# A change to a kernel

A Trainium2 kernel in raw Bass. Each change is traced through the code before it is run; then its result is given, and at the end why.

## The inputs

From the reference program:

~~~python
kernel_name = 'mk_metaformer_d4_conv_nhwc768_r4_90e6b5'
~~~

The reference program's inputs, by name, type and shape:

~~~text
x: float32 [1, 16, 16, 192]
L0_conv_wq: float32 [12, 16, 192]
L0_conv_bq: float32 [12, 16]
L0_conv_wk: float32 [12, 16, 192]
L0_conv_bk: float32 [12, 16]
L0_conv_wv: float32 [12, 16, 192]
L0_conv_bv: float32 [12, 16]
L0_conv_rel_pos_h: float32 [31, 16]
L0_conv_rel_pos_w: float32 [31, 16]
L0_conv_proj_w: float32 [192, 192]
L0_conv_proj_b: float32 [192]
L0_ffn_Wg: float32 [192, 8]
L0_ffn_W1: float32 [8, 192, 768]
L0_ffn_b1: float32 [8, 768]
L0_ffn_W2: float32 [8, 768, 192]
L0_ffn_b2: float32 [8, 192]
L1_conv_qkv_w: float32 [192, 576]
L1_conv_qkv_b: float32 [576]
L1_conv_proj_w: float32 [192, 192]
L1_conv_proj_b: float32 [192]
L1_conv_rel_pos_h: float32 [63, 16]
L1_conv_rel_pos_w: float32 [63, 16]
L1_ffn_Wr: float32 [192, 8]
L1_ffn_br: float32 [8]
L1_ffn_Wfc: float32 [8, 192, 768]
L1_ffn_bfc: float32 [8, 768]
L1_ffn_Wproj: float32 [8, 768, 192]
L1_ffn_bproj: float32 [8, 192]
L2_conv_qkv_w: float32 [192, 576]
L2_conv_qkv_b: float32 [576]
L2_conv_proj_w: float32 [192, 192]
L2_conv_proj_b: float32 [192]
L2_conv_rel_pos_h: float32 [63, 16]
L2_conv_rel_pos_w: float32 [63, 16]
L2_ffn_ln1_w: float32 [192]
L2_ffn_ln2_w: float32 [192]
L2_ffn_c_attn_w: float32 [576, 192]
L2_ffn_c_proj_w: float32 [192, 192]
L2_ffn_w_g: float32 [8, 192]
L2_ffn_c_fc: float32 [8, 192, 768]
L2_ffn_c_proj_e: float32 [8, 768, 192]
L3_conv_gate_w: float32 [8, 192]
L3_conv_w1: float32 [8, 768, 192]
L3_conv_b1: float32 [8, 768]
L3_conv_w2: float32 [8, 192, 768]
L3_conv_b2: float32 [8, 192]
L3_conv_ws1: float32 [768, 192]
L3_conv_bs1: float32 [768]
L3_conv_ws2: float32 [192, 768]
L3_conv_bs2: float32 [192]
L3_ffn_Wg_s: float32 [1, 192, 384]
L3_ffn_Wu_s: float32 [1, 192, 384]
L3_ffn_Wd_s: float32 [1, 384, 192]
L3_ffn_Wg_r: float32 [8, 192, 384]
L3_ffn_Wu_r: float32 [8, 192, 384]
L3_ffn_Wd_r: float32 [8, 384, 192]
L3_ffn_W_router: float32 [192, 8]
L3_ffn_expert_bias: float32 [8]
~~~

## The kernel

This version passes the check below. Parts that the changes do not touch are left out, as marked.

~~~python
from contextlib import ExitStack
import concourse.bass as bass
from concourse import mybir
F32 = mybir.dt.float32
F32R = mybir.dt.float32r
U32 = mybir.dt.uint32
ALU = mybir.AluOpType
ACT = mybir.ActivationFunctionType
AX = mybir.AxisListType
P = 128
SIDE = 16
T = SIDE * SIDE
TT = T // P
C = 192
KC = 2
CH = C // KC
CR = C - P
NH = 12
HD = C // NH
SLOT = 64
PAIRS = NH // 2
GROUPS = NH // 4
REL = 2 * SIDE - 1
RELS = 2 * REL
RELW = RELS * NH
RELH = RELW // KC
E = 8
HB = 3
CAP = 64
NEG = -3.0e38
CONST = {}
# ... lines 32 to 36 left out
CONST_W = _at
ATTN = (dict(rel=True, eps=1e-6), dict(rel=True, eps=1e-6), dict(rel=True, eps=1e-6), dict(rel=False, eps=1e-5))
MOE = (
# ... lines 40 to 45 left out
BASE = [sum(m["n"] for m in MOE[:i] if not m["cap"]) for i in range(len(MOE) + 1)]
EP = E // 2
SHIFT = (0, 0, 0, 0, 1)
USED = ((0, 0), (4, 4), (8, 8), (9, 9), (14, 13))
FUNC = {"relu": ACT.Relu, "gelu_tanh": ACT.Gelu_apprx_tanh, "gelu": ACT.Gelu, "glu": ACT.Silu}
BLOCKS = (("attn", 0), ("moe", 0), ("attn", 1), ("moe", 1), ("attn", 2), ("attn", 3), ("moe", 2), ("moe", 3), ("moe", 4))
LN_WEIGHT = {("attn", 3): 0, ("moe", 2): 1}
def metaformer_kernel(nc, a, out):
    ctx = ExitStack()
    with ctx:
        def sb(name, shape, dt=F32):
            return ctx.enter_context(nc.sbuf_tensor(name, shape, dt))
        def sem(name):
            return ctx.enter_context(nc.semaphore(name))
# ... lines 60 to 68 left out
        xT = sb("xT", [P, KC, T])
        consts = sb("consts", [P, CONST_W])
        ident = consts[:, CONST["ident"]]
        wqkv = sb("wqkv", [CH, 4, KC, 3 * C])
        wproj = sb("wproj", [P, 4, GROUPS, C])
        bqkv = sb("bqkv", [P, 3, 3 * C])
        bproj = sb("bproj", [P, 3, C])
        bq4 = sb("bq4", [P, 3, C])
        bq_col = sb("bq_col", [CH, 3, KC])
        reltab = sb("reltab", [CH, 3, RELH])
        qTs = sb("qTs", [CH, KC, T])
        relall = sb("relall", [P, TT, RELS, NH])
        rel = sb("rel", [P, TT, 2, SIDE, NH])
        q_st = sb("q_st", [P, TT, NH, SLOT])
        k_st = sb("k_st", [P, TT, NH, SLOT])
        v_st = sb("v_st", [P, TT, NH, 32])
        qT = sb("qT", [P, PAIRS, T])
        kT = sb("kT", [P, PAIRS, 2, T])
        hplace = sb("hplace", [P, 768])
        yplace = sb("yplace", [P, C])
        nmax = sb("nmax", [P, 2, TT, 2])
        rsum = sb("rsum", [P, 2, TT, 2])
        rinv = sb("rinv", [P, 2, TT, 2])
        probs = sb("probs", [P, 2, TT, 2, T])
        pT = sb("pT", [P, 2, TT, 2, T])
        oT = sb("oT", [P, GROUPS, T])
        w1 = [sb(f"w1_{s}", [P, KC * 768]) for s in range(4)]
        w2 = [sb(f"w2_{s}", [P, 2 * HB * C]) for s in range(4)]
        w1 += [wqkv[:, :, :, :].rearrange("p i c n -> p (i c n)")[:, k * KC * 768:(k + 1) * KC * 768] for k in range(2)]
        w2 += [wproj[:, :, :, :].rearrange("p i g n -> p (i g n)")[:, 0:2 * HB * C],
               bqkv[:, :, :].rearrange("p i n -> p (i n)")[:, 0:2 * HB * C]]
        w1 += [kT[:, :, :, :].rearrange("p a h t -> p (a h t)")[:, k * KC * 768:(k + 1) * KC * 768] for k in range(2)]
        w2 += [qT[:, :, :].rearrange("p a t -> p (a t)")[:, 0:2 * HB * C],
               relall[:, :, :, :].rearrange("p t r n -> p (t r n)")[:, 0:2 * HB * C]]
        wr = sb("wr", [P, 5, KC, E])
        rbias = sb("rbias", [P, 2, TT, E])
        b1 = sb("b1", [P, 3, 9 * 2 * HB])
        b2 = sb("b2", [9, 3, C])
        lnw = sb("lnw", [CH, 2, KC])
        w1_hi, w1_lo = sb("w1_hi", [P, KC, 768], F32R), sb("w1_lo", [P, KC, 768], F32R)
        xT_hi, xT_lo = sb("xT_hi", [P, KC, T], F32R), sb("xT_lo", [P, T], F32R)
# ... lines 110 to 126 left out
        comb = probs[:, 1].rearrange("p t h k -> p t (h k)")
        combT = pT[:, 0].rearrange("p t h k -> p (t h) k")
        xdT = pT[0:CH, 1].rearrange("p t h k -> p t (h k)")
        hplaceT = hid[:, 0:HB, :].rearrange("p c t -> p (c t)")
        scratch = nc.dram_tensor("rel_scratch", [3, T, RELW], F32, kind="Internal").ap()
        bank = [ctx.enter_context(nc.psum_tensor(f"bank{i}", [P, 512], F32)) for i in range(8)]
        B_QT0, B_QK, B_REL, B_V = 0, (1, 2), (3, 4, 5, 6), 7
        B_KT, B_QT = (0, 1, 2), (3, 4, 5)
        B_S, B_PT, B_O, B_PROJ = ((6, 7), (0, 1)), (2, 3), (4, 5, 4), (6, 7)
        B_H, B_Y, B_R, B_B2 = (0, 1, 2), (3, 4), 5, 6
        B_LN, B_WARM = (7, 6), 0
        B_XD, B_HP, B_HT, B_YP, B_SUM = (0, 1), ((0, 1), (2, 3)), (5, 6), 7, 4
        x_in, c_in = sem("x_in"), sem("consts_in")
        aw_in = [sem(f"attn_weights_in{i}") for i in range(4)]
        mw_in = [sem(f"moe_small_in{i}") for i in range(5)]
        w1_in = [sem(f"expert_w1_in{s}") for s in range(8)]
        w2_in = [sem(f"expert_w2_in{s}") for s in range(8)]
        rel_out = [sem(f"rel_to_dram{t}") for t in range(TT)]
        rel_in = [sem(f"rel_from_dram{t}") for t in range(TT)]
        y_out = sem("result_out")
        dve_own, pool_own = sem("dve_own"), sem("pool_own")
        pool_ready = sem("pool_constants_ready")
        kst_ready = sem("k_onehots_ready")
        var_ready, rstd_ready, xn_ready = sem("var_ready"), sem("rstd_ready"), sem("xn_ready")
        xT_psum, xT_act, xT_dve = sem("xT_psum"), sem("xT_act"), sem("xT_dve")
        qTs_psum, qTs_ready = sem("qTs_psum"), sem("qTs_ready")
        qk_psum, k_ready = sem("qk_psum"), sem("k_ready")
        rel_psum, rel_dve, rel_act = sem("rel_psum"), sem("rel_copied_dve"), sem("rel_copied_act")
        q_ready, q_rel_ready, q_clear = sem("q_ready"), sem("q_rel_ready"), sem("q_rel_cleared")
        kw_psum, kw_act, kw_dve = sem("keys_w_psum"), sem("keys_w_act"), sem("keys_w_dve")
        v_psum, v_ready = sem("v_psum"), sem("v_ready")
        kT_psum, kT_dve, kT_act = sem("kT_psum"), sem("kT_dve"), sem("kT_act")
        qT_psum, qT_dve, qT_act = sem("qT_psum"), sem("qT_dve"), sem("qT_act")
        s_psum, nmax_ready, exp_ready = sem("scores_psum"), sem("nmax_ready"), sem("exp_ready")
        rinv_ready, p_ready, p_ready_dve = sem("rinv_ready"), sem("probs_ready"), sem("probs_ready_dve")
        pT_psum, pT_dve, pT_act = sem("pT_psum"), sem("pT_dve"), sem("pT_act")
        o_psum, o_ready = sem("o_psum"), sem("o_ready")
        proj_psum = sem("proj_psum")
# ... lines 165 to 175 left out
        hpT_psum, hpT_act, hpT_dve = sem("pair_hiddenT_psum"), sem("pair_hiddenT_act"), sem("pair_hiddenT_dve")
        yp_psum, yp_ready, sum_psum = sem("pair_out_psum"), sem("pair_out_ready"), sem("sum_psum")
        y_psum, acc_done = sem("expert_out_psum"), sem("expert_out_added")
        def w1_cols(w, b):
            w = w[:, :] if len(w.shape) == 2 else w[:, :, :].rearrange("p k n -> p (k n)")
            return w.rearrange("p (k n) -> p k n", k=KC)[:, :, b * 2 * P:(b + 1) * 2 * P]
        def ln_bank(t, rows):
            return bank[B_LN[t]][0:rows, 0:KC * P].rearrange("p (k n) -> p k n", k=KC)
        def keys_of(n, t):
            return (t + 1) * P if n == 3 else T
        def scores_bank(n, p, t):
            return bank[B_S[p % 2][t]][:, :].rearrange("p (h k) -> p h k", h=2)[:, :, 0:keys_of(n, t)]
        def split_count(m):
            return m + 1 if m < 2 else m
        def rel_ap(i, t, along):
            step_h, step_w = SIDE * RELW, RELW
            if along == 0:
                first_at, step_h = t * (SIDE // TT) * NH, step_h + NH
            else:
                first_at, step_w = REL * NH, step_w + NH
            return bass.AP(scratch.tensor, i * T * RELW + t * P * RELW + first_at,
                           [[step_h, SIDE // TT], [step_w, SIDE], [1, SIDE * NH]])
        def sides(n):
            return 1 if n == 0 else 2
        def rel_copies(n, t):
            return sum(TT * sides(i) for i in range(n)) + (t + 1) * sides(n)
        def kw_bank(i, row):
            return bank[B_REL[i]][row:row + SIDE, 0:3 * P].rearrange("p (a k) -> p a k", a=3)
        def kw_rows(i, head):
            row = head * SLOT + HD + SIDE
            return kT[row:row + SIDE, 3 * (i // 2):3 * (i // 2) + 3, head, (i % 2) * P:(i % 2 + 1) * P]
        block = ctx.enter_context(nc.Block())
        @block.sync
        def _(sp):
            def load_expert(m, j, i):
                e = 2 * j + i
                s = e if m == 2 else (i + SHIFT[m]) % 2
                first = isinstance(j, int) and j == 0
                last = 2 * j + BASE[m] + i - 1
                two_slots = s < 2 and not (first and m in (0, 3))
                if s in (4, 5):
                    sp.wait_ge(qk_psum, 3 * TT)
                elif s in (6, 7):
                    sp.wait_ge(s_psum, len(ATTN) * PAIRS * TT)
                elif m == 3 and first:
                    sp.wait_ge(yp_psum, 1)
                elif two_slots:
# ... lines 223 to 230 left out
            def load_attn(i):
                sp.dma_start(wqkv[:, i], a[f"A{i}_wqkv"]).then_inc(aw_in[i], 16)
                sp.dma_start(wproj[:, i], a[f"A{i}_wproj"]).then_inc(aw_in[i], 16)
                if ATTN[i]["rel"]:
                    sp.dma_start(bq_col[:, i], a[f"A{i}_bq"]).then_inc(aw_in[i], 16)
                    sp.dma_start(reltab[:, i], a[f"A{i}_reltab"]).then_inc(aw_in[i], 16)
                    sp.dma_start(bqkv[:, i], a[f"A{i}_bqkv"].partition_broadcast(P)).then_inc(aw_in[i], 16)
                    sp.dma_start(bproj[:, i], a[f"A{i}_bproj"].partition_broadcast(P)).then_inc(aw_in[i], 16)
            def load_small(m):
                sp.dma_start(wr[0:a[f"M{m}_wr"].shape[0], m], a[f"M{m}_wr"]).then_inc(mw_in[m], 16)
                if MOE[m]["rbias"]:
                    for t in range(TT):
                        sp.dma_start(rbias[:, m // 4, t], a[f"M{m}_rbias"].partition_broadcast(P)).then_inc(mw_in[m], 16)
                if MOE[m]["b"]:
                    n = MOE[m]["n"]
                    k = (0, 1, None, 2)[m]
                    sp.dma_start(b1[:, k, 0:n * 2 * HB], a[f"M{m}_b1"]).then_inc(mw_in[m], 16)
                    sp.dma_start(b2[0:n, k], a[f"M{m}_b2"]).then_inc(mw_in[m], 16)
            sp.dma_start(x[:, :, :], a["x"].rearrange("(t p) c -> p t c", p=P)).then_inc(x_in, 16)
            sp.dma_start(consts[:, :], a["consts"]).then_inc(c_in, 16)
            load_attn(0)
            load_small(0)
# ... lines 253 to 300 left out
        def _(pool):
            own = [0]
            def then(ins):
                own[0] += 1
                ins.then_inc(pool_own, 1)
            def ln(n):
                pool.wait_ge(var_ready, n + 1)
                pool.tensor_tensor(rstd[:, :], var_eps[:, :], minus_half[:, :], ALU.pow).then_inc(rstd_ready, 1)
            pool.memset(minus_half[:, :], -0.5).then_inc(pool_own, 1)
            pool.wait_ge(pool_own, 1)
            ln(0)
            pool.memset(q_st[:, :, :, :], 0.0).then_inc(pool_ready, 1)
            pool.memset(k_st[:, :, :, :], 0.0).then_inc(pool_ready, 1)
            pool.memset(v_st[:, :, :, :], 0.0).then_inc(pool_ready, 1)
            pool.memset(kT[:, :, :, :], 0.0).then_inc(pool_ready, 1)
            pool.memset(gates[:, :, E:E + 1], 1.0).then_inc(pool_ready, 1)
            pool.wait_ge(c_in, 16)
            pool.wait_ge(pool_ready, 2)
            for t in range(TT):
                at = CONST["onehot"].start + t * 2 * SIDE
                oh = consts[:, at:at + 2 * SIDE].unsqueeze(1).broadcast_to([P, NH, 2 * SIDE])
                pool.tensor_copy(k_st[:, t, :, HD:HD + 2 * SIDE], oh).then_inc(kst_ready, 1)
                at = CONST["rowhot"].start + t * SIDE
                oh = consts[:, at:at + SIDE].unsqueeze(1).broadcast_to([P, NH, SIDE])
                pool.tensor_copy(q_st[:, t, :, HD + SIDE:HD + 2 * SIDE], oh).then_inc(kst_ready, 1)
            def attn(n):
                if not ATTN[n]["rel"]:
                    pool.wait_ge(qT_psum, 3 * n)
                    pool.memset(q_st[:, :, :, HD:HD + 2 * SIDE], 0.0).then_inc(q_clear, 1)
                for p in range(PAIRS):
                    g = n * PAIRS + p
                    for t in range(1 if p == 0 else 0, TT):
                        pool.wait_ge(rinv_ready, TT * g + t + 1)
                        keys = keys_of(n, t)
                        pr = probs[:, p % 2, t, :, 0:keys]
                        pool.tensor_tensor(pr, pr, rinv[:, p % 2, t].unsqueeze(2).broadcast_to([P, 2, keys]), ALU.mult)\
                            .then_inc(p_ready, 1)
            nln = 1
            for kind, n in BLOCKS:
                if kind == "attn":
                    if n == 3:
                        ln(nln)
                        nln += 1
                    if n > 0:
                        ln(nln)
                        nln += 1
                    attn(n)
                else:
                    ln(nln)
                    nln += 1
                    if n == 2:
                        pool.wait_ge(gates_ready, n + 1)
                        for t in range(TT):
                            pool.wait_ge(disp_ready, t + 1)
                            pool.tensor_tensor(comb[:, t].rearrange("p (e c) -> p e c", e=E),
                                               disp[:, t].rearrange("p (e c) -> p e c", e=E),
                                               gates[:, t, 0:E].unsqueeze(2).broadcast_to([P, E, CAP]), ALU.mult)\
                                .then_inc(comb_ready, 1)
        @block.scalar
        def _(act):
            def x_transposed(k, weight):
                kind, n = BLOCKS[k]
                split_too = kind == "moe" and not MOE[n]["cap"]
                rows = P if split_too else CH
                for t in range(TT if split_too else 0):
                    act.wait_ge(xT_psum, TT * k + t + 1)
                    act.activation(xT_hi[:, :, t * P:(t + 1) * P], ln_bank(t, P), ACT.Copy).then_inc(xT_hi_ready, 1)
                act.wait_ge(xT_psum, TT * k + 1)
                if split_too:
                    act.wait_ge(xT_lo_ready, TT * (split_count(n) - 1) + 1)
                for c in range(KC if weight is not None else 0):
                    act.wait_ge(mw_in[2], 32)
                    ins = act.activation(xT[0:CH, c, 0:P], ln_bank(0, CH)[:, c], ACT.Copy, scale=lnw[:, weight, c:c + 1])
                if weight is None:
                    ins = act.activation(xT[0:rows, :, 0:P], ln_bank(0, rows), ACT.Copy)
                ins.then_inc(xT_act, 1)
            def attn(n):
                if ATTN[n]["rel"]:
                    for t in range(TT):
                        act.wait_ge(rel_psum, 4 * n + 2 * t + 2)
                        offsets = sides(n) * REL
                        act.activation(relall[:, t, 0:offsets, NH // 2:NH],
                                       bank[B_REL[2 * t + 1]][:, 0:offsets * NH // 2].rearrange("p (r n) -> p r n", n=NH // 2),
                                       ACT.Copy).then_inc(rel_act, 1)
                if n == 0:
                    act.wait_ge(pool_ready, 4)
                    for i in range(4):
                        act.wait_ge(kw_psum, i + 1)
                        act.activation(kw_rows(i, 0), kw_bank(i, HD + SIDE), ACT.Copy).then_inc(kw_act, 1)
                rows = HD + SIDE if n == 0 else SLOT
                for b in range(3):
                    act.wait_ge(kT_psum, 3 * n + b + 1)
                    act.activation(kT[0:rows, 2 * b:2 * b + 2, 0, :],
                                   bank[B_KT[b]][0:rows, :].rearrange("p (a t) -> p a t", a=2), ACT.Copy).then_inc(kT_act, 1)
                for b in (0, 2):
                    act.wait_ge(qT_psum, 3 * n + b + 1)
                    act.activation(qT[:, 2 * b:2 * b + 2, :].rearrange("p a t -> p (a t)"), bank[B_QT[b]][:, :], ACT.Copy).then_inc(qT_act, 1)
                def exps(p):
                    for t in range(TT):
                        act.wait_ge(nmax_ready, 2 * (n * PAIRS + p) + t + 1)
                        for h in range(2):
                            act.activation(probs[:, p % 2, t, h, 0:keys_of(n, t)], scores_bank(n, p, t)[:, h], ACT.Exp, bias=nmax[:, p % 2, t, h:h + 1],
                                           accum_out=rsum[:, p % 2, t, h:h + 1]).then_inc(exp_ready, 1)
                exps(0)
                exps(1)
                for p in range(PAIRS):
                    act.wait_ge(pT_psum, n * PAIRS + p + 1)
                    act.activation(pT[:, p % 2, 0].rearrange("p h t -> p (h t)"), bank[B_PT[0]][:, :], ACT.Copy).then_inc(pT_act, 1)
                    if p + 2 < PAIRS:
                        exps(p + 2)
                    if p % 2:
                        g = p // 2
                        act.wait_ge(o_psum, n * PAIRS + p + 1)
                        act.activation(oT[:, g, :], bank[B_O[g]][:, 0:T], ACT.Copy).then_inc(o_ready, 1)
            def split(m, j, i, b):
                s = (i + SHIFT[m]) % 2
                if b == 0:
                    act.wait_ge(w1_in[s], 16 * (j + USED[m][s] + 1))
                act.activation(w1_cols(w1_hi, b), w1_cols(w1[s], b), ACT.Copy).then_inc(w1_hi_ready, 1)
            def places():
                act.wait_ge(xd_psum, 1)
                act.activation(xdT[:, 0], bank[B_XD[0]][0:CH, :], ACT.Copy, scale=lnw[:, 1, 0:1]).then_inc(xd_act, 1)
                def gelu(ep):
                    for b in range(2):
                        act.wait_ge(hp_psum, 2 * ep + b + 1)
                        if ep and b:
                            act.wait_ge(hpT_psum, 2 * ep)
                        act.activation(hplace[:, b * 384:(b + 1) * 384], bank[B_HP[ep % 2][b]][:, 0:384], ACT.Gelu)\
                            .then_inc(hp_ready, 1)
                gelu(0)
                act.wait_ge(combT_psum, 2)
                act.activation(combT[:, 2:4, :].rearrange("p a t -> p (a t)"), bank[B_HT[1]][:, :], ACT.Copy).then_inc(combT_act, 1)
                for ep in range(EP):
                    act.wait_ge(hpT_psum, 2 * ep + 1)
                    act.activation(hplaceT[:, 0:384], bank[B_HT[0]][:, 0:384], ACT.Copy).then_inc(hpT_act, 1)
                    if ep + 1 < EP:
                        gelu(ep + 1)
            def moe(m, k):
                cfg = MOE[m]
                act.wait_ge(negm_ready, m + 1)
# ... lines 441 to 444 left out
                def expert(j, i, last=False):
                    g = BASE[m] + i
                    for b in range(HB):
                        act.wait_ge(h_psum, 3 * (2 * j + g) + b + 1)
                        if cfg["act"] == "glu":
                            act.activation(silu_g[:, b, :], bank[B_H[b]][:, 0:T], ACT.Silu).then_inc(silu_ready, 1)
                        elif not cfg["b"]:
                            act.activation(hid[:, 2 * b:2 * b + 2, :].rearrange("p c t -> p (c t)"), bank[B_H[b]][:, :],
                                           FUNC[cfg["act"]]).then_inc(h_ready, 1)
                        else:
                            kb = (0, 1, None, 2)[m]
                            for c in range(2):
                                at = (2 * j + i) * 2 * HB + 2 * b + c
                                ins = act.activation(hid[:, 2 * b + c, :], bank[B_H[b]][:, c * T:(c + 1) * T],
                                                     FUNC[cfg["act"]], bias=b1[:, kb, bass.ds(at, 1)])
                            ins.then_inc(h_ready, 1)
                        if not last:
                            split(m, j + i, 1 - i, b)
                if cfg["cap"]:
                    return places()
                expert(0, 0)
                if cfg["b"]:
                    kb = (0, 1, None, 2)[m]
                    act.wait_ge(gT_psum, kb + 1)
                    act.activation(gT[0:cfg["n"], :], bank[B_R][0:cfg["n"], T:2 * T], ACT.Copy).then_inc(gT_ready, 1)
                expert(0, 1)
                with act.Fori(1, (cfg["n"] - 1) // 2) as j:
                    for i in range(2):
                        expert(j, i)
                if cfg["n"] > E:
                    expert(E // 2, 0, last=True)
                else:
                    expert(E // 2 - 1, 0)
                    expert(E // 2 - 1, 1, last=True)
            k = 0
            for kind, n in BLOCKS:
                if kind == "moe" and n != 2:
                    for b in range(HB):
                        split(n, 0, 0, b)
                x_transposed(k, LN_WEIGHT.get((kind, n)))
                if kind == "attn":
                    attn(n)
                else:
                    moe(n, k)
                k += 1
        @block.tensor
        def _(pe):
            def x_transposed(k, n):
                if k == 0:
                    pe.wait_ge(c_in, 16)
                wide = P if BLOCKS[k][0] == "moe" and BLOCKS[k][1] != 2 else CH
                if k:
                    stay_warm(5)
                for t in range(TT):
                    pe.wait_ge(xn_ready, 2 * n + t + 1)
                    for c in range(KC):
                        ins = pe.transpose(bank[B_LN[t]][0:wide, c * P:(c + 1) * P], xn[:, t, c * wide:(c + 1) * wide], ident)
                    ins.then_inc(xT_psum, 1)
            def stay_warm(times, b=B_WARM):
                for _ in range(times):
                    pe.matmul(bank[b][:, 0:2 * P], ident, consts[:, 0:2 * P], start=True, stop=True)
            def attn(n, k):
                pe.wait_ge(aw_in[n], 96 if ATTN[n]["rel"] else 32)
                pe.wait_ge(xT_act, k + 1)
                pe.wait_ge(xT_dve, k + 1)
                if ATTN[n]["rel"]:
                    for h in range(KC):
                        for c in range(KC):
                            ins = pe.matmul(bank[B_QT0][0:CH, h * T:(h + 1) * T], wqkv[:, n, c, h * CH:(h + 1) * CH],
                                            xT[0:CH, c, :], start=(c == 0), stop=(c == KC - 1))
                    ins.then_inc(qTs_psum, 1)
                def values():
                    for t in range(TT):
                        for c in range(KC):
                            ins = pe.matmul(bank[B_V][:, t * C:(t + 1) * C], xT[0:CH, c, t * P:(t + 1) * P],
                                            wqkv[:, n, c, 2 * C:3 * C], start=(c == 0), stop=(c == KC - 1))
                    ins.then_inc(v_psum, 1)
                if ATTN[n]["rel"]:
                    values()
                if ATTN[n]["rel"]:
                    pe.wait_ge(qTs_ready, 2 * (n + 1))
                    for t in range(TT):
                        for h in range(KC):
                            cols = sides(n) * REL * NH // 2
                            pe.matmul(bank[B_REL[2 * t + h]][:, 0:cols], qTs[:, h, t * P:(t + 1) * P], reltab[:, n, 0:cols],
                                      start=True, stop=True).then_inc(rel_psum, 1)
                for t in range(TT):
                    for c in range(KC):
                        ins = pe.matmul(bank[B_QK[t]][:, 0:2 * C], xT[0:CH, c, t * P:(t + 1) * P], wqkv[:, n, c, 0:2 * C],
                                        start=(c == 0), stop=(c == KC - 1))
                    ins.then_inc(qk_psum, 1)
                if not ATTN[n]["rel"]:
                    values()
                if n == 0:
                    pe.wait_ge(rel_dve, TT)
                    pe.wait_ge(rel_act, TT)
                    for i in range(4):
                        half, key_rows = i // 2, range(i % 2 * (SIDE // 2), (i % 2 + 1) * (SIDE // 2))
                        for kh in key_rows:
# ... lines 544 to 546 left out
                            for head in range(2):
                                row = head * SLOT + HD + SIDE
                                at = (kh - key_rows[0]) * SIDE
                                ins = pe.matmul(kw_bank(i, row)[:, :, at:at + SIDE].rearrange("p a k -> p k a"), tokens,
                                                offsets[:, head], start=True, stop=True)
                        ins.then_inc(kw_psum, 1)
                if n == 0:
                    pe.wait_ge(kst_ready, 2 * TT)
                pe.wait_ge(k_ready, TT * (n + 1))
                for b in range(3):
                    if b == 1:
                        pe.wait_ge(q_ready, TT * (n + 1))
                    for p in range(2):
                        for t in range(TT):
                            h = 2 * (2 * b + p)
                            ins = pe.transpose(bank[B_KT[b]][:, p * T + t * P:p * T + (t + 1) * P],
                                               k_st[:, t, h:h + 2, :].rearrange("p h s -> p (h s)"), ident)
                    ins.then_inc(kT_psum, 1)
                pe.wait_ge(v_ready, n + 1)
                stay_warm(3 if n in (1, 2) else 0, B_V)
                if n == 0:
                    pe.wait_ge(kw_act, 4)
                    pe.wait_ge(kw_dve, 4)
                if ATTN[n]["rel"]:
                    pe.wait_ge(q_rel_ready, rel_copies(n, TT - 1))
                else:
                    pe.wait_ge(q_clear, 1)
                for b in range(3):
                    for p in range(2):
                        for t in range(TT):
                            h = 2 * (2 * b + p)
                            ins = pe.transpose(bank[B_QT[b]][:, p * T + t * P:p * T + (t + 1) * P],
                                               q_st[:, t, h:h + 2, :].rearrange("p h s -> p (h s)"), ident)
                    ins.then_inc(qT_psum, 1)
                def scores(p):
                    b = p // 2
                    if p == 0:
                        pe.wait_ge(kT_act, 3 * (n + 1))
                        pe.wait_ge(kT_dve, 3 * (n + 1))
                        pe.wait_ge(qT_act, 2 * n + 1)
                    if p == 2:
                        pe.wait_ge(qT_dve, n + 1)
                    if p == 4:
                        pe.wait_ge(qT_act, 2 * n + 2)
                    for t in range(TT):
                        pe.matmul(scores_bank(n, p, t), qT[:, p, t * P:(t + 1) * P], kT[:, p, :, 0:keys_of(n, t)],
                                  start=True, stop=True).then_inc(s_psum, 1)
                def project(g):
                    pe.wait_ge(o_ready, GROUPS * n + g + 1)
                    for t in range(TT):
                        ins = pe.matmul(bank[B_PROJ[t]][:, 0:C], oT[:, g, t * P:(t + 1) * P], wproj[:, n, g, :],
                                        start=(g == 0), stop=(g == GROUPS - 1))
                        if g == GROUPS - 1:
                            ins.then_inc(proj_psum, 1)
                scores(0)
                scores(1)
                for p in range(PAIRS):
                    g = n * PAIRS + p
                    if p == 0:
                        pe.wait_ge(qT_dve, n + 1)
                    for t in range(TT):
                        if p == 0 and t == 0:
                            pe.wait_ge(p_ready_dve, n + 1)
                        else:
                            pe.wait_ge(p_ready, (TT * PAIRS - 1) * n + TT * p + t)
                        for h in range(2):
                            for kt in range(keys_of(n, t) // P):
                                ins = pe.transpose(bank[B_PT[kt]][:, h * T + t * P:h * T + (t + 1) * P],
                                                   probs[:, p % 2, t, h, kt * P:(kt + 1) * P], ident)
                    ins.then_inc(pT_psum, 1)
                    if p + 2 < PAIRS:
                        scores(p + 2)
                    else:
                        project(p + 2 - PAIRS)
                    pe.wait_ge(pT_act, g + 1)
                    pe.wait_ge(pT_dve, g + 1)
                    if p == 0:
                        pe.wait_ge(qT_act, 2 * n + 2)
                    if p == 4:
                        pe.wait_ge(o_ready, GROUPS * n + 1)
                    for kt in range(TT):
                        for h in range(2):
                            row = 32 * ((2 * p + h) % 4)
                            first_q = kt * P if n == 3 else 0
                            ins = pe.matmul(bank[B_O[p // 2]][row:row + 32, first_q:T], v_st[:, kt, 2 * p + h, :],
                                            pT[:, p % 2, kt, h, first_q:T], start=(kt == 0), stop=(kt == TT - 1),
                                            skip_group_check=(n == 3))
                    ins.then_inc(o_psum, 1)
                project(GROUPS - 1)
            def places():
                pe.wait_ge(sel_ready, 1)
                earlier, ones = consts[:, CONST["earlier"]], consts[:, CONST["ones"]]
                pe.matmul(bank[B_R][:, 64:64 + E], earlier, sel[:, 0, :], start=True, stop=True)
                pe.matmul(bank[B_R][:, 64 + E:64 + 2 * E], ones, sel[:, 0, :], start=True, stop=False)
                pe.matmul(bank[B_R][:, 64 + E:64 + 2 * E], earlier, sel[:, 1, :], start=False, stop=True)\
                    .then_inc(pos_psum, 1)
                for t in range(TT):
                    pe.wait_ge(disp_ready, t + 1)
                    for c in range(KC):
                        ins = pe.matmul(bank[B_XD[c]][0:CH, :], xn[:, t, c * CH:(c + 1) * CH], disp[:, t],
                                        start=(t == 0), stop=(t == TT - 1))
                ins.then_inc(xd_psum, 1)
                def up(ep):
# ... lines 650 to 654 left out
                    for b in range(2):
                        for c in range(KC):
                            for ab in range(2):
                                e = 2 * ep + ab
                                ins = pe.matmul(bank[B_HP[ep % 2][b]][ab * CAP:(ab + 1) * CAP, 0:384],
                                                xdT[:, c, e * CAP:(e + 1) * CAP],
                                                w1[e][0:CH, c * 768 + b * 384:c * 768 + (b + 1) * 384],
                                                start=(c == 0), stop=(c == KC - 1))
                        ins.then_inc(hp_psum, 1)
                def add(ep):
                    pe.wait_ge(yp_ready, ep + 1)
                    if ep == 0:
                        pe.wait_ge(combT_act, 1)
                        pe.wait_ge(combT_dve, 1)
                    for t in range(TT):
                        ins = pe.matmul(bank[B_SUM][:, t * C:(t + 1) * C], combT[:, ep, t * P:(t + 1) * P], yplace[:, :],
                                        start=(ep == 0 and t == 0), stop=(ep == EP - 1), skip_group_check=True)
                    if ep == EP - 1:
                        ins.then_inc(sum_psum, 1)
# ... lines 674 to 711 left out
                add(EP - 1)
            def moe(m, k):
                cfg = MOE[m]
                pe.wait_ge(mw_in[m], {0: 48, 1: 80, 2: 32, 3: 48, 4: 48}[m])
                def router():
                    pe.wait_ge(xT_act, k + 1)
                    pe.wait_ge(xT_dve, k + 1)
                    for t in range(TT):
                        for c in range(KC):
                            rows = CH if cfg["cap"] else (P, CR)[c]
                            ins = pe.matmul(bank[B_R][:, t * E:(t + 1) * E], xT[0:rows, c, t * P:(t + 1) * P],
                                            wr[0:rows, m, c, :], start=(c == 0), stop=(c == KC - 1))
                    ins.then_inc(r_psum, 1)
                def expert(j, i):
                    g = BASE[m] + i
                    s = (i + SHIFT[m]) % 2
                    glu = cfg["act"] == "glu"
                    very_first = isinstance(j, int) and j == 0 and i == 0
                    if very_first:
                        pe.wait_ge(xT_lo_ready, TT * split_count(m))
                    for b in range(HB):
                        if very_first and b == 1:
                            router()
                        pe.wait_ge(w1_lo_ready, 3 * (2 * j + g) + b + 1)
                        for c2 in range(2):
                            at = (2 * b + c2) * P
                            for q, (w, xs) in enumerate(((w1_hi[:, 0, at:at + P], xT_hi[:, 0, :]),
                                                         (w1_hi[:, 0, at:at + P], xT_lo[:, :]),
                                                         (w1_hi[:, 1, at:at + P], xT_hi[:, 1, :]),
                                                         (w1_lo[:, 0, at:at + P], xT_hi[:, 0, :]),
                                                         (w1_lo[0:CR, 1, at:at + P], xT_hi[0:CR, 1, :]))):
                                ins = pe.matmul(bank[B_H[b]][:, c2 * T:(c2 + 1) * T], w, xs, start=(q == 0), stop=(q == 4))
                        ins.then_inc(h_psum, 1)
                    pe.wait_ge(w2_in[s], 16 * (j + USED[m][s] + 1))
                    pe.wait_ge(acc_done, 2 * (2 * j + g))
                    nc2 = HB if glu else 2 * HB
                    for c in range(nc2):
                        if glu:
                            pe.wait_ge(glu_ready, 3 * (2 * j + g - BASE[4]) + c + 1)
                        elif c % 2 == 0:
                            pe.wait_ge(h_ready, 3 * (2 * j + g) + c // 2 + 1)
                        for t in range(TT):
                            ins = pe.matmul(bank[B_Y[t]][:, 0:C], hid[:, c, t * P:(t + 1) * P], w2[s][:, c * C:(c + 1) * C],
                                            start=(c == 0), stop=(c == nc2 - 1))
                            if c == nc2 - 1:
                                ins.then_inc(y_psum, 1)
                if cfg["cap"]:
                    router()
                    return places()
                for i in range(2):
                    expert(0, i)
                    if cfg["b"]:
                        kb = (0, 1, None, 2)[m]
                        n = cfg["n"]
                        if i == 0:
                            pe.wait_ge(gates_ready, m + 1)
                            for t in range(TT):
                                ins = pe.transpose(bank[B_R][0:n, T + t * P:T + (t + 1) * P], gates[:, t, 0:n], ident)
                            ins.then_inc(gT_psum, 1)
                        else:
                            pe.wait_ge(gT_ready, kb + 1)
                            for t in range(TT):
                                ins = pe.matmul(bank[B_B2][:, t * C:(t + 1) * C], gT[0:n, t * P:(t + 1) * P], b2[0:n, kb, :],
                                                start=True, stop=True)
                            ins.then_inc(b2_psum, 1)
                with pe.Fori(1, E // 2) as j:
                    for i in range(2):
                        expert(j, i)
                if cfg["n"] > E:
                    expert(E // 2, 0)
            nln = 0
            for k, (kind, n) in enumerate(BLOCKS):
                if (kind, n) == ("attn", 3):
                    nln += 1
                x_transposed(k, nln)
                nln += 1
                (attn if kind == "attn" else moe)(n, k)
        @block.vector
        def _(dve):
            own = [0]
            def then(ins):
                own[0] += 1
                ins.then_inc(dve_own, 1)
            def settle():
                dve.wait_ge(dve_own, own[0])
# ... lines 797 to 816 left out
            def x_transposed(k, weight):
                kind, n = BLOCKS[k]
                split_too = kind == "moe" and not MOE[n]["cap"]
                rows = P if split_too else CH
                for t in range(TT if split_too else 0):
                    dve.wait_ge(xT_hi_ready, TT * (split_count(n) - 1) + t + 1)
                    tok = slice(t * P, (t + 1) * P)
                    dve.tensor_tensor(xT_lo[:, tok], ln_bank(t, P)[:, 0], xT_hi[:, 0, tok].bitcast(F32), ALU.subtract)
                    dve.tensor_tensor(xT_hi[CR:P, 1, tok], ln_bank(t, P)[CR:P, 1], xT_hi[CR:P, 1, tok].bitcast(F32), ALU.subtract)\
                        .then_inc(xT_lo_ready, 1)
                dve.wait_ge(xT_psum, TT * (k + 1))
                for c in range(KC if weight is not None else 0):
                    dve.wait_ge(mw_in[2], 32)
                    ins = dve.tensor_scalar(xT[0:CH, c, P:T], ln_bank(1, CH)[:, c], lnw[:, weight, c:c + 1], None, ALU.mult)
                if weight is None:
                    ins = dve.tensor_copy(xT[0:rows, :, P:T], ln_bank(1, rows))
                ins.then_inc(xT_dve, 1)
            def attn(n):
# ... lines 835 to 845 left out
                if n == 0:
                    dve.wait_ge(pool_ready, 5)
                def values():
                    dve.wait_ge(v_psum, n + 1)
                    for t in range(TT):
                        vp = bank[B_V][:, t * C:(t + 1) * C].rearrange(heads, h=NH)
                        if ATTN[n]["rel"]:
                            ins = dve.tensor_tensor(v_st[:, t, :, 0:HD], vp, bqkv[:, n, 2 * C:3 * C].rearrange(heads, h=NH), ALU.add)
                        else:
                            ins = dve.tensor_copy(v_st[:, t, :, 0:HD], vp)
                    ins.then_inc(v_ready, 1)
# ... lines 857 to 899 left out
                dve.wait_ge(qT_psum, 3 * n + 2)
                dve.tensor_copy(qT[:, 2:4, :].rearrange("p a t -> p (a t)"), bank[B_QT[1]][:, :]).then_inc(qT_dve, 1)
                def row_max(p, *tiles):
                    for t in tiles or range(TT):
                        dve.wait_ge(s_psum, 2 * (n * PAIRS + p) + t + 1)
                        s = scores_bank(n, p, t)
                        if n == 3:
                            mask = consts[:, CONST["causal"]].unsqueeze(1).broadcast_to([P, 2, P])
                            own_keys = s[:, :, t * P:(t + 1) * P]
                            then(dve.tensor_tensor(own_keys, own_keys, mask, ALU.add))
                            settle()
                        dve.tensor_reduce(nmax[:, p % 2, t, :], s, AX.X, ALU.max, negate=True).then_inc(nmax_ready, 1)
                def recip(p, t):
                    dve.wait_ge(exp_ready, 4 * (n * PAIRS + p) + 2 * (t + 1))
                    dve.reciprocal(rinv[:, p % 2, t], rsum[:, p % 2, t]).then_inc(rinv_ready, 1)
                row_max(0)
                row_max(1, 0)
                recip(0, 0)
                dve.wait_ge(rinv_ready, TT * n * PAIRS + 1)
                keys = keys_of(n, 0)
                pr = probs[:, 0, 0, :, 0:keys]
                dve.tensor_tensor(pr, pr, rinv[:, 0, 0].unsqueeze(2).broadcast_to([P, 2, keys]), ALU.mult)\
                    .then_inc(p_ready_dve, 1)
                recip(0, 1)
                row_max(1, 1)
                for p in range(PAIRS):
                    if p + 1 < PAIRS:
                        for t in range(TT):
                            recip(p + 1, t)
                    dve.wait_ge(pT_psum, n * PAIRS + p + 1)
                    first_q = P if n == 3 else 0
                    dve.tensor_copy(pT[:, p % 2, 1, :, first_q:T],
                                    bank[B_PT[1]][:, :].rearrange("p (h t) -> p h t", h=2)[:, :, first_q:T]).then_inc(pT_dve, 1)
                    if p + 2 < PAIRS:
                        row_max(p + 2)
                settle()
                at = []
                for t in range(TT):
                    dve.wait_ge(proj_psum, TT * n + t + 1)
                    then(dve.tensor_tensor((tln if n == 3 else x)[:, t], bank[B_PROJ[t]][:, 0:C], (tln if n == 3 else xb)[:, t], ALU.add))
                    at.append(own[0])
                return at
            def split(m, j, i, b):
                s = (i + SHIFT[m]) % 2
                dve.wait_ge(w1_hi_ready, 3 * (2 * j + BASE[m] + i) + b + 1)
                dve.tensor_tensor(w1_cols(w1_lo, b), w1_cols(w1[s], b), w1_cols(w1_hi, b).bitcast(F32), ALU.subtract)\
                    .then_inc(w1_lo_ready, 1)
            def moe(m):
                cfg = MOE[m]
                iota = consts[:, CONST["iota"]]
                dve.wait_ge(r_psum, m + 1)
                lp = bank[B_R][:, 0:TT * E].rearrange("p (t e) -> p t e", t=TT)
# ... lines 952 to 1002 left out
                def hidden(j, i, last=False):
                    for b in range(HB):
                        if cfg["act"] == "glu":
                            dve.wait_ge(silu_ready, 3 * (2 * j + i) + b + 1)
                            dve.tensor_tensor(hid[:, b, :], silu_g[:, b, :], bank[B_H[b]][:, T:2 * T], ALU.mult)\
                                .then_inc(glu_ready, 1)
                        if not last:
                            split(m, j + i, 1 - i, b)
                def add(j, i):
                    g = BASE[m] + i
                    for t in range(TT):
                        dve.wait_ge(y_psum, 2 * (2 * j + g) + t + 1)
                        dve.scalar_tensor_tensor(x[:, t, :], bank[B_Y[t]][:, 0:C], gates[:, t, bass.ds(2 * j + i, 1)],
                                                 x[:, t, :], ALU.mult, ALU.add).then_inc(acc_done, 1)
                if cfg["cap"]:
                    then(dve.tensor_tensor(x[:, :, :], x[:, :, :], tln[:, :, :], ALU.add))
                    dve.wait_ge(xd_psum, 1)
                    dve.tensor_scalar(xdT[:, 1], bank[B_XD[1]][0:CH, :], lnw[:, 1, 1:2], None, ALU.mult).then_inc(xd_dve, 1)
                    dve.wait_ge(combT_psum, 1)
                    dve.tensor_copy(combT[:, 0:2, :].rearrange("p a t -> p (a t)"), bank[B_HT[0]][:, :]).then_inc(combT_dve, 1)
# ... lines 1023 to 1030 left out
                    settle()
                    return
                for i in range(2):
                    hidden(0, i)
# ... lines 1035 to 1041 left out
                with dve.Fori(1, (cfg["n"] - 1) // 2) as j:
                    for i in range(2):
                        hidden(j, i)
                        add(j, i)
                if cfg["n"] > E:
                    hidden(E // 2, 0, last=True)
                    add(E // 2, 0)
                else:
                    for i in range(2):
                        hidden(E // 2 - 1, i, last=i == 1)
                        add(E // 2 - 1, i)
                dve.wait_ge(acc_done, 2 * BASE[m + 1])
            dve.wait_ge(x_in, 16)
            nln, at = 0, None
            for k, (kind, n) in enumerate(BLOCKS):
                if (kind, n) == ("attn", 3):
                    ln(nln, x, 1e-5, tln, src_at=at)
                    nln += 1
                    dve.wait_ge(xn_ready, 2 * nln)
                    ln(nln, tln, 1e-5)
                elif (kind, n) == ("moe", 2):
                    ln(nln, tln, 1e-5, src_at=at)
                else:
                    ln(nln, x, (ATTN if kind == "attn" else MOE)[n]["eps"], twice=kind == "moe", m=n if kind == "moe" else None,
                       src_at=at)
                nln += 1
                x_transposed(k, LN_WEIGHT.get((kind, n)))
                for b in range(1, HB if kind == "moe" and n != 2 else 1):
                    split(n, 0, 0, b)
                at = (attn if kind == "attn" else moe)(n)
def _layout(i):
    import numpy as np
    def rows(w):
        return np.ascontiguousarray(w.reshape(KC, CH, -1).transpose(1, 0, 2))
    def heads_padded(w):
        p = np.zeros((GROUPS, 4, 32, w.shape[1]), w.dtype)
        p[:, :, :HD] = w.reshape(GROUPS, 4, HD, -1)
        return np.ascontiguousarray(p.reshape(GROUPS, P, -1).transpose(1, 0, 2))
    def rel_table(th, tw, n):
        t = np.zeros((NH // KC, HD, RELS, NH // KC), th.dtype)
        tw = tw[:REL]
        both = np.concatenate([th[:REL], tw if n else tw[::-1]], 0).T
        for h in range(NH // KC):
            t[h, :, :, h] = both
        return np.ascontiguousarray(t.reshape(CH, RELH))
    def rows_twice(w):
        return np.ascontiguousarray(np.stack([w[:P], np.concatenate([w[P:], w[P:]], 0)], 1))
    def up_twice(w):
        return np.stack([rows_twice(v).reshape(P, -1) for v in w], 0)
    def up(w):
        return np.ascontiguousarray(w.reshape(w.shape[0], KC, CH, -1).transpose(0, 2, 1, 3).reshape(w.shape[0], CH, -1))
    def down(w):
        n = w.shape[0]
        return np.ascontiguousarray(w.reshape(n, -1, P, C).transpose(0, 2, 1, 3).reshape(n, P, -1))
    def cols(b):
        return np.ascontiguousarray(b.reshape(b.shape[0], -1, P).transpose(2, 0, 1).reshape(P, -1))
# ... lines 1098 to 1143 left out
def kernel(**inputs):
# ... lines 1145 to 1150 left out
    for name, v in _layout({k: _np.asarray(v) for k, v in inputs.items()}).items():
        v = _np.ascontiguousarray(v)
        arrays[f"in_{name}_dram"] = v
        args[name] = nc.dram_tensor(f"in_{name}_dram", v.shape, _mybir.dt.from_np(v.dtype), kind="ExternalInput").ap()
    out = nc.dram_tensor("out_dram", (T, C), F32, kind="ExternalOutput").ap()
# ... lines 1156 to 1159 left out
~~~

## The check

Each version is built for the chip and then run in the instruction-level simulator with its race detector on. The run must end, and the outputs must be finite and agree with the reference within bounds. A version can fail by a data race, a semaphore race, a deadlock, NaN or inf, wrong values, a read of memory that it has not written, or a refusal by the build. The simulator fills memory that was never written with NaN and refuses most reads of bytes that still belong to an earlier tile.

## Change 1, to the kernel above

~~~diff
--- before.py
+++ after.py
@@ -89,6 +89,7 @@
         nmax = sb("nmax", [P, 2, TT, 2])
         rsum = sb("rsum", [P, 2, TT, 2])
         rinv = sb("rinv", [P, 2, TT, 2])
+        warm = sb("warm", [P, T])
         probs = sb("probs", [P, 2, TT, 2, T])
         pT = sb("pT", [P, 2, TT, 2, T])
         oT = sb("oT", [P, GROUPS, T])
@@ -145,7 +146,7 @@
         rel_in = [sem(f"rel_from_dram{t}") for t in range(TT)]
         y_out = sem("result_out")
         dve_own, pool_own = sem("dve_own"), sem("pool_own")
-        pool_ready = sem("pool_constants_ready")
+        pool_ready, warm_ready = sem("pool_constants_ready"), sem("warm_up_operand_ready")
         kst_ready = sem("k_onehots_ready")
         var_ready, rstd_ready, xn_ready = sem("var_ready"), sem("rstd_ready"), sem("xn_ready")
         xT_psum, xT_act, xT_dve = sem("xT_psum"), sem("xT_act"), sem("xT_dve")
@@ -185,6 +186,8 @@
             return (t + 1) * P if n == 3 else T
         def scores_bank(n, p, t):
             return bank[B_S[p % 2][t]][:, :].rearrange("p (h k) -> p h k", h=2)[:, :, 0:keys_of(n, t)]
+        def probsT_bank(p, kt):
+            return bank[(B_S[1] if p == PAIRS - 1 else B_PT)[kt]]
         def split_count(m):
             return m + 1 if m < 2 else m
         def rel_ap(i, t, along):
@@ -405,7 +408,7 @@
                 exps(1)
                 for p in range(PAIRS):
                     act.wait_ge(pT_psum, n * PAIRS + p + 1)
-                    act.activation(pT[:, p % 2, 0].rearrange("p h t -> p (h t)"), bank[B_PT[0]][:, :], ACT.Copy).then_inc(pT_act, 1)
+                    act.activation(pT[:, p % 2, 0].rearrange("p h t -> p (h t)"), probsT_bank(p, 0)[:, :], ACT.Copy).then_inc(pT_act, 1)
                     if p + 2 < PAIRS:
                         exps(p + 2)
                     if p % 2:
@@ -490,11 +493,10 @@
         @block.tensor
         def _(pe):
             def x_transposed(k, n):
+                wide = P if BLOCKS[k][0] == "moe" and BLOCKS[k][1] != 2 else CH
+                stay_warm(9 if BLOCKS[k] == ("attn", 3) else 5)
                 if k == 0:
                     pe.wait_ge(c_in, 16)
-                wide = P if BLOCKS[k][0] == "moe" and BLOCKS[k][1] != 2 else CH
-                if k:
-                    stay_warm(5)
                 for t in range(TT):
                     pe.wait_ge(xn_ready, 2 * n + t + 1)
                     for c in range(KC):
@@ -502,7 +504,7 @@
                     ins.then_inc(xT_psum, 1)
             def stay_warm(times, b=B_WARM):
                 for _ in range(times):
-                    pe.matmul(bank[b][:, 0:2 * P], ident, consts[:, 0:2 * P], start=True, stop=True)
+                    pe.matmul(bank[b][:, 0:T], warm[:, 0:P], warm[:, :], start=True, stop=True)
             def attn(n, k):
                 pe.wait_ge(aw_in[n], 96 if ATTN[n]["rel"] else 32)
                 pe.wait_ge(xT_act, k + 1)
@@ -563,7 +565,7 @@
                                                k_st[:, t, h:h + 2, :].rearrange("p h s -> p (h s)"), ident)
                     ins.then_inc(kT_psum, 1)
                 pe.wait_ge(v_ready, n + 1)
-                stay_warm(3 if n in (1, 2) else 0, B_V)
+                stay_warm(3 if n < 3 else 0, B_V)
                 if n == 0:
                     pe.wait_ge(kw_act, 4)
                     pe.wait_ge(kw_dve, 4)
@@ -600,28 +602,20 @@
                             ins.then_inc(proj_psum, 1)
                 scores(0)
                 scores(1)
-                for p in range(PAIRS):
-                    g = n * PAIRS + p
-                    if p == 0:
-                        pe.wait_ge(qT_dve, n + 1)
+                def probs_transposed(p):
                     for t in range(TT):
                         if p == 0 and t == 0:
                             pe.wait_ge(p_ready_dve, n + 1)
                         else:
-                            pe.wait_ge(p_ready, (TT * PAIRS - 1) * n + TT * p + t)
+                            pe.wait_ge(p_ready, (TT * PAIRS - 1) * n + TT * p + (t if p < PAIRS - 1 else TT - 1))
                         for h in range(2):
                             for kt in range(keys_of(n, t) // P):
-                                ins = pe.transpose(bank[B_PT[kt]][:, h * T + t * P:h * T + (t + 1) * P],
+                                ins = pe.transpose(probsT_bank(p, kt)[:, h * T + t * P:h * T + (t + 1) * P],
                                                    probs[:, p % 2, t, h, kt * P:(kt + 1) * P], ident)
                     ins.then_inc(pT_psum, 1)
-                    if p + 2 < PAIRS:
-                        scores(p + 2)
-                    else:
-                        project(p + 2 - PAIRS)
-                    pe.wait_ge(pT_act, g + 1)
-                    pe.wait_ge(pT_dve, g + 1)
-                    if p == 0:
-                        pe.wait_ge(qT_act, 2 * n + 2)
+                def values_summed(p):
+                    pe.wait_ge(pT_act, n * PAIRS + p + 1)
+                    pe.wait_ge(pT_dve, n * PAIRS + p + 1)
                     if p == 4:
                         pe.wait_ge(o_ready, GROUPS * n + 1)
                     for kt in range(TT):
@@ -632,6 +626,19 @@
                                             pT[:, p % 2, kt, h, first_q:T], start=(kt == 0), stop=(kt == TT - 1),
                                             skip_group_check=(n == 3))
                     ins.then_inc(o_psum, 1)
+                pe.wait_ge(qT_dve, n + 1)
+                for p in range(PAIRS - 2):
+                    probs_transposed(p)
+                    scores(p + 2)
+                    if p == 0:
+                        pe.wait_ge(qT_act, 2 * n + 2)
+                    values_summed(p)
+                probs_transposed(PAIRS - 2)
+                project(0)
+                probs_transposed(PAIRS - 1)
+                values_summed(PAIRS - 2)
+                values_summed(PAIRS - 1)
+                project(1)
                 project(GROUPS - 1)
             def places():
                 pe.wait_ge(sel_ready, 1)
@@ -779,6 +786,7 @@
                         expert(j, i)
                 if cfg["n"] > E:
                     expert(E // 2, 0)
+            pe.wait_ge(warm_ready, 1)
             nln = 0
             for k, (kind, n) in enumerate(BLOCKS):
                 if (kind, n) == ("attn", 3):
@@ -929,7 +937,7 @@
                     dve.wait_ge(pT_psum, n * PAIRS + p + 1)
                     first_q = P if n == 3 else 0
                     dve.tensor_copy(pT[:, p % 2, 1, :, first_q:T],
-                                    bank[B_PT[1]][:, :].rearrange("p (h t) -> p h t", h=2)[:, :, first_q:T]).then_inc(pT_dve, 1)
+                                    probsT_bank(p, 1)[:, :].rearrange("p (h t) -> p h t", h=2)[:, :, first_q:T]).then_inc(pT_dve, 1)
                     if p + 2 < PAIRS:
                         row_max(p + 2)
                 settle()
@@ -1051,6 +1059,7 @@
                         hidden(E // 2 - 1, i, last=i == 1)
                         add(E // 2 - 1, i)
                 dve.wait_ge(acc_done, 2 * BASE[m + 1])
+            dve.memset(warm[:, :], 1.0).then_inc(warm_ready, 1)
             dve.wait_ge(x_in, 16)
             nln, at = 0, None
             for k, (kind, n) in enumerate(BLOCKS):
~~~

### Trace

1. The hunks, in order.
   - New SBUF `warm` [128, 256] F32, 1024 bytes per partition, placed between `rinv` and `probs`.
   - New semaphore `warm_ready`.
   - New `probsT_bank(p, kt)`: banks 2 and 3 for p = 0..4, banks 0 and 1 for p = 5. It is used by the ACT copy, the PE transposes and the DVE copy.
   - `x_transposed` on PE: `stay_warm` now also runs at k = 0, ahead of the `c_in` wait, and runs 9 times for attn 3. Bank 0.
   - `stay_warm` takes `warm` for both operands.
   - `stay_warm(3, B_V)` now also runs for n = 0. Bank 7.
   - The PE pair loop is split into `probs_transposed` and `values_summed`. The tail becomes T4, project(0), T5, V4, V5, project(1), project(2).
   - PE waits `warm_ready` once. DVE issues `dve.memset(warm[:, :], 1.0)` first.

2. Is `warm` legal and written before it is read? The memset fills all 128 partitions and 256 columns. PE's very first instruction is `pe.wait_ge(warm_ready, 1)`, ahead of the first `x_transposed`. The matmul takes `warm[:, 0:P]` as 128x128 stationary and 256 moving columns, both F32 in SBUF, and writes 256 fp32 columns of one bank (1 KiB of 2 KiB). The values are 128.0, finite. Nothing printed writes `warm` again. Closed by that wait.

3. Does `stay_warm` still need the constants? It no longer reads `consts`. The transposes that read `ident` still follow `pe.wait_ge(c_in, 16)` at k = 0. Closed.

4. Space: growth is 1 KiB, and the total cannot be formed because some allocations are left out. The printed large buffers come to roughly 172 KiB of about 208 KiB, so nothing printed points at the limit. One semaphore is added; the printed ones are well below 256.

5. Bank 0 at k = 0: the five matmuls are the first PSUM accesses, and the next user of bank 0 is PE itself (`B_QT0`), with `start=(c == 0)`. No other engine touches bank 0 before `qTs_psum`. Closed by PE program order; the Trainium skill states on its TensorE page that matmuls start and complete in program order.

6. Bank 7 for n = 0: PE wrote values there, and DVE reads them in `values()`. The three matmuls come after `pe.wait_ge(v_ready, n + 1)`, i.e. 1, and `v_ready` is raised by the second t's instruction on DVE's in-order queue. Earlier, bank 7 was `B_LN[0]`, read for xT and covered by `xT_act` and `xT_dve` at the start of `attn`. Later, scores(0) writes bank 7 from PE. The kw results are in banks 3 to 6, untouched. Closed.

7. Transposing pair 5 into banks 0 and 1 is the serious question: these hold scores of pair 5 (`B_S[5 % 2]` = (0, 1)). Could an exp or a maximum still be reading them?
   - The wait for p = 5 is `(TT*PAIRS - 1)*n + TT*p + TT - 1` = 11n + 11, at t = 0 as well.
   - Pool raises `p_ready` 11 times per block: pair 0 once (t = 1), the others twice. So 11n + 11 is met only by pair 5, t = 1, of block n.
   - That Pool multiply waits `rinv_ready` 2g + 2. The reciprocal behind it waits `exp_ready` 4g + 4, that is, all four exps of pair 5 have finished reading banks 0 and 1.
   - Each exp waited for `nmax_ready`, which follows the DVE reduction and, for n = 3, the mask write.
   With the old per-t wait, tile 0's transposes would write bank 0 at columns of both heads and, for n < 3, bank 1 while exp of t = 1 still reads it. The `TT - 1` closes that.

8. Pairs 0 to 4 in banks 2 and 3: T4 overwrites what pair 3's copies read. `values_summed(3)` precedes T4 and waits `pT_act` and `pT_dve` at 6n + 4. For p = 0, bank 2 is released by `kT_act`/`kT_dve` in scores(0) and bank 3 by `qT_act` 2n + 1. Closed. The banks 4 and 5 waits also survive: `pe.wait_ge(qT_dve, n + 1)` before the loop and `qT_act` 2n + 2 ahead of `values_summed(0)`.

9. Does T5 running before V4 spoil `pT`? ACT and DVE, on `pT_psum` 6n + 6, write `pT[:, 1]`. Its last readers are the matmuls of V3, before T5 in PE order, so they are complete when `pT_psum` rises. V4 reads `pT[:, 0]`, which pair 5 does not write. V4 waits 6n + 5 and V5 waits 6n + 6. While ACT and DVE read banks 2 and 3 for pair 4, PE writes 6 and 7 (project(0)) and then 0 and 1; while they read 0 and 1, PE writes bank 4. No bank meets itself.

10. Both sides of the renamed bank agree: ACT reads `probsT_bank(p, 0)`, DVE `probsT_bank(p, 1)`, PE writes `probsT_bank(p, kt)`. For n = 3, t = 0 has 128 keys, so bank 1's query columns 0..127 of each head are not transposed. DVE copies only `first_q:T`, from 128 on. Bank 0 receives t = 0 and t = 1 for both heads, all 512 columns.

11. Output banks: V4 waits `o_ready` 3n + 1 before reusing bank 4. V4 writes rows 0 to 63 and V5 rows 64 to 127, each head its own quadrant, so the start flags stay apart. project(0) writes banks 6 and 7 after T4 waited 11n + 9, which is pair 4 fully exponentiated. project(1) moved later but still runs between g = 0 and g = 2, and nothing else writes 6 and 7 in between.

12. Deadlock? T5 needs pair 5's probabilities. scores(5) is in PE's trip p = 3; row_max(5) ends DVE's trip 3; exps(5) is in ACT's trip 3; recip(5) opens DVE's trip 4. None waits on V4 or V5. ACT's trip 3 `o_psum` 6n + 4 comes from V3, whose `pT_act` precedes exps(5). ACT's trip 5 waits `o_psum` 6n + 6 after issuing the pair-5 copy that V5 needs. No cycle.

13. After the block: bank 0 is rewritten by the next `stay_warm` (9 times for attn 3, after attn 2). V5 waited `pT_act` and `pT_dve` 6n + 6, so both copies out of banks 0 and 1 are done. For moe 2, `comb` and `xdT` alias `probs[:, 1]` and `pT[:, 1]`; their PE readers T5 and V5 precede the PE work that `xd_psum` and the dispatch depend on. The interior of `places` and parts of `moe` are left out, but the diff leaves their semaphore counts unchanged.

14. Weighing: no fault remains. The riskiest access is the transpose of pair 5 into the very banks its scores occupied, and `TT * p + (t if p < PAIRS - 1 else TT - 1)` closes it through the exp, reciprocal and multiply chain. The forecast is that the version passes, with the left-out lines as the residual doubt.

Verdict before the run: it passes the check (chance of passing: 94 in 100).

### Result

The version passed the check.

## Why change 1 passed

A near version failed with a data race:

~~~text
PsumBankConflict: PSUM bank conflict (core 0): PE WRITE(bank1) and the earlier Activation READ(bank1) both use PSUM bank 1, partitions 0-31, and nothing orders them: the earlier instruction is Activation instruction #41 and engine PE is only synchronized with Activation instructions through #39.
Prior Instruction I-574 : ACT Activation out=[dt.float32@probs_set+1792:[[2048, 128], [1, 256]], dt.float32@rsum_set+7:[[8, 128], [1, 1]]] in=[dt.float32@bank1_set+256:[[512, 128], [1, 256]], dt.float32@nmax_set+7:[[8, 128], [1, 1]], 1, 0] func=ActivationFunctionType.Exp  update:S[exp_ready]++1
[cut]
~~~

From that version to this one:

~~~diff
--- before.py
+++ after.py
@@ -608,5 +608,5 @@
                             pe.wait_ge(p_ready_dve, n + 1)
                         else:
-                            pe.wait_ge(p_ready, (TT * PAIRS - 1) * n + TT * p + t)
+                            pe.wait_ge(p_ready, (TT * PAIRS - 1) * n + TT * p + (t if p < PAIRS - 1 else TT - 1))
                         for h in range(2):
                             for kt in range(keys_of(n, t) // P):
~~~

The riskiest place is pair 5, whose probabilities are now transposed into the banks that held its scores. `bank[(B_S[1] if p == PAIRS - 1 else B_PT)[kt]]` gives banks 0 and 1. Scores of tile t lie in bank t there, and for n < 3 the tile-0 transposes write both banks, one per kt.

The code keeps this safe by waiting at both tiles for 11n + 2·5 + 1 = 11n + 11. Pool raises `p_ready` 11 times a block, so only the multiply of pair 5, tile 1 meets that count. That multiply waits `rinv_ready` 2g + 2, whose reciprocal waits `exp_ready` 4g + 4: all four exps of pair 5 have finished.

The near version waits 11n + 10 at tile 0, which proves only tile 0's two exps. Its message names PE writing bank 1 against an Exp reading `bank1_set+256`, with `rsum_set+7`: odd pair, t = 1, h = 1. PE was synchronized through #39, the reader is #41. Pair 5 in block 0 is the likely pair, as the message prints no pair number.

The rule, two engines in one bank and quadrant with nothing ordering them, is the message's. The Trainium skill's PSUM page likewise makes ScalarE reading against TensorE writing a collision. In the kernel before the change the per-t wait was harmless, because all pairs were transposed into banks 2 and 3, which no exp reads.

On a chip. No chip run of this version is shown, and a pass in the simulator leaves that open.

The trace in hindsight. The forecast was right. Step 7 decided it: it recounted 11n + 11, followed it to `exp_ready` 4g + 4, and said that the old per-t wait would let tile 0 write bank 1 "while exp of t = 1 still reads it". The near run failed on just that access. Step 13 rests partly on the left-out parts of `places` and `moe`, and step 4 on a partial sum. The pass settles the space doubt and, for the simulator only, the reordered tail of steps 9, 11 and 12.

To carry over. When an output is moved into PSUM banks that another engine still reads, recheck each wait ahead of the first write against every reader of every bank and quadrant written: a per-tile wait fits only if it, together with the waits before it, covers the readers of every bank and quadrant that the tile's write touches.
